# AdaLN block: long-convolution mixer, gated MLP, two-expert feed-forward

A Trainium2 kernel in raw Bass, and a series of changes to it. Each change is traced through the code, then its result is given.

Phase 1 walks the tokens in groups of 512 with lagged steps: the vector and GpSimd engines normalise `res` in place, the scalar engine squares, scales and evacuates, and the tensor engine transposes and projects into PSUM banks. The results are kept as `x2T` and as three bf16 parts in `xv`, which a loop of Toeplitz matmuls convolves with a filter summed from exponential decays. Phase 3 then runs the output projection, the gated MLP and the two-expert feed-forward with the mixer of one group beside the feed-forward of the group before it. Early setup data such as `raw_sb`, `wmod_sb`, `filt` and `mod_sb` lies inside `x2T` and `y_all` (the same bytes as `xv`) until those are filled. Every order between engines and DMAs comes from named semaphores, in `S` and `toep_in`, with cumulative counts, and from program order on each queue.

## The inputs

The reference program's inputs, by name, type and shape:

~~~text
L0_attn_u: float32 [32, 256, 128]
L0_attn_pre_norm_w: float32 [128]
L0_attn_in_proj_w: float32 [384, 128]
L0_attn_short_w: float32 [384, 1, 3]
L0_attn_short_b: float32 [384]
L0_attn_log_poles: float32 [128, 16, 1]
L0_attn_residues: float32 [128, 16]
L0_attn_D_skip: float32 [128]
L0_attn_out_proj_w: float32 [128, 128]
L0_attn_post_norm_w: float32 [128]
L0_attn_l1_w: float32 [336, 128]
L0_attn_l2_w: float32 [336, 128]
L0_attn_l3_w: float32 [128, 336]
L0_ffn_gate_w: float32 [2, 128]
L0_ffn_w1: float32 [2, 128, 512]
L0_ffn_b1: float32 [2, 512]
L0_ffn_w2: float32 [2, 512, 128]
L0_ffn_b2: float32 [2, 128]
L0_ffn_sw1: float32 [128, 512]
L0_ffn_sb1: float32 [512]
L0_ffn_sw2: float32 [512, 128]
L0_ffn_sb2: float32 [128]
L0_c: float32 [32, 128]
L0_wmod: float32 [128, 768]
~~~

## The kernel

This version passes the check below.

~~~python
from contextlib import ExitStack
import concourse.bass as bass
from concourse import mybir
F32 = mybir.dt.float32
F32R = mybir.dt.float32r
BF16 = mybir.dt.bfloat16
ALU = mybir.AluOpType
ACT = mybir.ActivationFunctionType
ds = bass.ds
P = 128
LN_EPS = 1e-5
RMS_EPS = 1e-6
TILES = 4
GT = TILES * P
def pack_columns(widths):
    at, out = 0, {}
    for name, w in widths:
        out[name] = (at, at + w)
        at += w
    return out, at
def setup_columns(batch, poles, length):
    return pack_columns([("cT", batch), ("residues", poles), ("log_poles", poles), ("d_skip", 1),
                         ("short_w", 9), ("short_b", 3), ("pre_w", 1), ("post_w", 1), ("gate", 2),
                         ("ident", P), ("time", length)])
def weight_columns(hidden):
    return pack_columns([("out", P), ("down", 3 * hidden), ("up_b", 3 * hidden // P)])
def split_columns(ff, hidden):
    return pack_columns([("l1", ff), ("l2", ff), ("up", 3 * hidden), ("gate", P)])
def adaln_block(nc, x, setup, wmod, win, weights, raw, l3w, rows, out, batch, length, poles, ff, hidden):
    TOK = batch * length
    NG = TOK // GT
    NT = TOK // P
    SEQ = GT // length
    FFC = 3
    FW = ff // FFC
    UP = 3 * hidden // P
    CG = 8
    NCG = P // CG
    PARTS = 3
    REG = PARTS * CG * NT
    HW = 3 * P
    SLOTS = 4
    assert length == 2 * P and ff % FFC == 0 and FW <= P and NCG % SLOTS == 0
    sc, setup_w = setup_columns(batch, poles, length)
    wc, weights_w = weight_columns(hidden)
    fc, split_w = split_columns(ff, hidden)
    raw_w = split_w - P
    MOD = 7
    with ExitStack() as ctx:
        def sb(name, shape, dt=F32):
            return ctx.enter_context(nc.sbuf_tensor(name, shape, dt))
        def sem(name):
            return ctx.enter_context(nc.semaphore(name))
        bank = [ctx.enter_context(nc.psum_tensor(f"bank{i}", [P, 512], F32)) for i in range(8)]
        filt_dram = nc.dram_tensor("filter_parts", [P, PARTS * HW], BF16)
        mod_dram = nc.dram_tensor("modulation", [batch, MOD * P], F32)
        cst = sb("cst", [P, setup_w - length])
        w_sb = sb("w_sb", [P, weights_w])
        l3_sb = sb("l3_sb", [FW, FFC * P])
        w_hi = sb("w_hi", [P, split_w], F32R)
        w_lo = sb("w_lo", [P, split_w], F32R)
        res = sb("res", [P, TOK])
        x2T = sb("x2T", [P, TOK])
        xv = sb("xv", [P, NCG * REG], BF16)
        y_all = xv[:, :].bitcast(F32)
        toep_w = CG * PARTS * 2 * P
        stats = sb("stats", [P, TILES * 6])
        mv = sb("mv", [P, TILES * 2])
        rstd = sb("rstd", [P, TILES])
        sumsq = sb("sumsq", [P, TILES])
        rms = sb("rms", [P, TILES])
        half = sb("half", [P, TILES])
        gate_diff = sb("gate_diff", [P, 1])
        with ExitStack() as early:
            def sb1(name, width, dt=F32):
                return early.enter_context(nc.sbuf_tensor(name, [P, width], dt))
            toep = sb1("toep", SLOTS * toep_w, BF16)
            win_x1 = sb1("win_x1", P)
            win_taps = sb1("win_taps", 6 * P)
            silu_c = sb1("silu_c", batch)
            mod1 = sb1("mod1", SEQ * 2 * P)
            hT = [sb1(f"hT{i}", GT) for i in range(2)]
            hnorm, acc1, accv, xvT, rest = (sb1(n, GT) for n in ("hnorm", "acc1", "accv", "xvT", "rest"))
        hid = sb("hid", [P, UP * GT])
        mlp = sb("mlp", [FW, FFC * GT])
        yx, y2, yc, xin, ffo, cent2 = (sb(n, [P, GT]) for n in ("yx", "y2", "yc", "xin", "ffo", "cent2"))
        znorm = hn2 = yx
        zT, h2T, h2T1, h2T0 = ([sb(f"{n}_{h}", [P, GT], F32R) for h in ("hi", "lo")] for n in ("zT", "h2T", "h2T1", "h2T0"))
        mod3 = sb("mod3", [P, SEQ * 4 * P])
        modg = sb("modg", [P, SEQ * P])
        junk2 = sb("junk2", [P, GT], BF16)
        def C(name):
            return cst[:, sc[name][0]:sc[name][1]]
        def W(name):
            return w_sb[:, wc[name][0]:wc[name][1]]
        ident = C("ident")
        P1_LAG = 4
        wmod_at = TOK - raw_w - 6 * P
        filt_at = wmod_at - 3 * length - PARTS * HW // 2
        filt, filt_r, time = (x2T[:, filt_at + i * length:filt_at + (i + 1) * length] for i in range(3))
        filt_p = x2T[:, wmod_at - PARTS * HW // 2:wmod_at].bitcast(BF16)
        assert filt_at >= GT
        decay = [y_all[:, i * length:(i + 1) * length] for i in range(poles)]
        mod_at = poles * length
        mod_sb = y_all[0:batch, mod_at:mod_at + MOD * P]
        bias2 = y_all[0:batch, mod_at + MOD * P:mod_at + (MOD + 3) * P]
        sign = y_all[0:batch, mod_at + (MOD + 3) * P:mod_at + (MOD + 5) * P]
        taps_row = y_all[:, mod_at + (MOD + 5) * P:mod_at + (MOD + 11) * P]
        win_sb = y_all[:, mod_at + (MOD + 11) * P:mod_at + (MOD + 14) * P]
        raw_sb = x2T[:, TOK - raw_w:TOK]
        wmod_sb = x2T[:, TOK - raw_w - 6 * P:TOK - raw_w]
        names = """setup_in time_in wmod_in win_in raw_in w_in x_in0 x_in1 x_in2 rows_in mod_out filt_out silu mod_mm mod_a mod_b mod_c mod_ready
        half_set decay_done filt_acc filt_zero filt_sum filt_d filt_1 filt_2 filt_3 filt_ready win_scaled w_hi_s w_lo_s gate_set
        mod1_in bn1 mvar1 veps1 rstd1_s cent_s h_s sumsq1_s meps1 rms1_s hnorm_s trh hT_s z_s zx2_s acc_s x2_s tap1 conv_s
        xvT_s trx xv1_s rest_s xv2_s rest_free
        conv_mm y_act y_dve
        yc_s trY yx_s up_mm up_act up_dve outp y2_s sumsq2 meps2 rms2 znorm_s trZ zT_hi zT_lo l3_mm xu_g xu_s ag_s xn_s
        bn2 mvar2 veps2 rstd2_s cent2_s h2_s trH h2T_hi h2T_lo router x1_s x0_s down_mm down_free addb fin
        xin_in mod3_in modg_in stored""".split()
        S = {n: sem(n) for n in names}
        toep_in = [sem(f"toep_in{i}") for i in range(SLOTS)]
        passed = {str(e.engine): sem(f"passed{i}") for i, e in enumerate((nc.scalar, nc.vector, nc.gpsimd))}
        block = ctx.enter_context(nc.Block())
        x_tok = x.rearrange("(t p) c -> p t c", p=P)
        xin3 = xin[:, :].rearrange("p (t c) -> p t c", c=P)
        out_tok = out.rearrange("(t p) c -> p t c", p=P)
        res3 = res[:, :].rearrange("p (t c) -> p t c", c=P)
        def hold(engine, name, value):
            engine.wait_ge(S[name], value)
            engine.sem_inc(passed[str(engine.engine)], 1)
        def tok(s, j):
            return res[:, ds(s * GT + j * P, P)]
        def group(s):
            return res[:, ds(s * GT, GT)]
        def by_channel(ap):
            return ap.rearrange("p (j g c) -> p g c j", j=TILES, c=CG)
        def packed(ap):
            return ap.rearrange("p (g c j) -> p g c j", j=TILES, c=CG)
        def xv_part(n, s):
            v = xv[:, :].rearrange("p (g q) -> p g q", q=REG)[:, :, n * CG * NT:(n + 1) * CG * NT]
            return v.rearrange("p g (c t) -> p g c t", t=NT)[:, :, :, ds(s * TILES, TILES)]
        def y_group(s):
            v = y_all.rearrange("p (g q) -> p g q", q=REG // 2)[:, :, 0:CG * NT]
            return v.rearrange("p g (c t) -> p g c t", t=NT)[:, :, :, ds(s * TILES, TILES)]
        def mod_rows(first, count, s):
            v = mod_dram.ap()[ds(s * SEQ, SEQ), first * P:(first + count) * P]
            return bass.AP(tensor=v.tensor, offset=v.offset, ap=[[0, P]] + [list(d) for d in v.ap])
        def mod_tile(t, row, rows, b):
            at = (b * rows + row) * P
            return t[:, at:at + P]
        def per_sequence(t, row, rows):
            v = t[:, :].rearrange("p (b r c) -> p b r c", b=SEQ, r=rows)[:, :, row:row + 1, :]
            return v.to_broadcast([P, SEQ, TILES // SEQ, P])
        def tiles(ap):
            return ap.rearrange("p (b q c) -> p b q c", b=SEQ, c=P)
        def phase1(engine, step, setup_part=None):
            for s in range(P1_LAG):
                step(s, s % 2)
                if setup_part:
                    setup_part(s)
            with engine.Fori(P1_LAG // 2, NG // 2) as h:
                step(h * 2, 0, True)
                step(h * 2 + 1, 1, True)
            for s in range(NG, NG + P1_LAG):
                step(s, s % 2)
        def z_bank(n, odd_step, lag):
            return bank[(1, 5)[(odd_step + lag) % 2] + n]
        def has(s, g_lag, loop):
            return loop or 0 <= s - g_lag < NG
        def phase3(engine, step):
            step(0, True, False)
            with engine.Fori(1, NG) as s:
                step(s, True, True)
            step(NG, False, True)
        KS = UP + 2 * FFC
        UB = bank[4:8]
        def up_filled(s, k):
            return s * KS - UP + k + 1
        def up_emptied(s, k):
            return s * (KS // 2) - UP // 2 + k // 2 + 1
        @block.sync
        def _(sp):
            def row_copies(dst, first, count, partitions):
                src = bass.AP(tensor=rows.tensor, offset=first * P, ap=[[0, partitions], [1, count * P]])
                sp.dma_start(dst, src).then_inc(S["rows_in"], 16)
            sp.dma_start(cst[:, :], setup[:, 0:setup_w - length]).then_inc(S["setup_in"], 16)
            sp.dma_start(wmod_sb, wmod).then_inc(S["wmod_in"], 16)
            sp.dma_start(time, setup[:, setup_w - length:]).then_inc(S["time_in"], 16)
            row_copies(bias2, 0, 3, batch)
            row_copies(taps_row, 3, 6, P)
            sp.dma_start(win_sb, win).then_inc(S["win_in"], 16)
            sp.dma_start(res3[:, 0:P1_LAG * TILES, :], x_tok[:, 0:P1_LAG * TILES, :]).then_inc(S["x_in0"], 16)
            sp.dma_start(raw_sb, raw).then_inc(S["raw_in"], 16)
            sp.wait_ge(S["mod_ready"], 1)
            sp.dma_start(mod_dram.ap(), mod_sb).then_inc(S["mod_out"], 16)
            sp.wait_ge(S["mod_out"], 16)
            sp.dma_start(mod1[:, :], mod_rows(0, 2, 0)).then_inc(S["mod1_in"], 16)
            def load_x(first, end, done):
                tiles_of = slice(first * TILES, end * TILES)
                sp.dma_start(res3[:, tiles_of, :], x_tok[:, tiles_of, :]).then_inc(S[done], 16)
            def load_mod1(s):
                sp.wait_ge(S["h_s"], s)
                sp.dma_start(mod1[:, :], mod_rows(0, 2, s)).then_inc(S["mod1_in"], 16)
            load_x(P1_LAG, 2 * P1_LAG, "x_in1")
            load_mod1(1)
            load_x(2 * P1_LAG, NG, "x_in2")
            load_mod1(2)
            sp.dma_start(w_sb[:, :], weights).then_inc(S["w_in"], 16)
            sp.dma_start(l3_sb[:, :], l3w).then_inc(S["w_in"], 16)
            sp.wait_ge(S["filt_ready"], 1)
            sp.dma_start(filt_dram.ap(), filt_p).then_inc(S["filt_out"], 16)
            load_mod1(3)
            sp.wait_ge(S["filt_out"], 16)
            def load_toeplitz(cg, slot):
                src = filt_dram.ap()[ds(cg * CG, CG), 0:1]
                rows = bass.AP(tensor=src.tensor, offset=src.offset, ap=[[1, P], [HW, CG * PARTS], [1, 2 * P]])
                dst = toep[:, slot * toep_w:(slot + 1) * toep_w].rearrange("p (r k) -> p r k", k=2 * P)
                sp.dma_start(dst, rows).then_inc(toep_in[slot], 16)
            for slot in range(SLOTS):
                load_mod1(P1_LAG + slot)
                load_toeplitz(slot, slot)
            with sp.Fori(P1_LAG + SLOTS, NG) as s:
                load_mod1(s)
            with sp.Fori(1, NCG // SLOTS) as r:
                for slot in range(SLOTS):
                    sp.wait_ge(S["conv_mm"], (r - 1) * SLOTS + slot + 1)
                    load_toeplitz(r * SLOTS + slot, slot)
            sp.wait_ge(S["conv_mm"], NCG)
            sp.dma_start(xin3, x_tok[:, 0:TILES, :]).then_inc(S["xin_in"], 16)
            sp.dma_start(mod3[:, :], mod_rows(2, 4, 0)).then_inc(S["mod3_in"], 16)
            def step(s, mixer, ffn, last=False):
                if mixer and not last:
                    sp.wait_ge(S["xn_s"], s + 1)
                    sp.dma_start(xin3, x_tok[:, ds((s + 1) * TILES, TILES), :]).then_inc(S["xin_in"], 16)
                    sp.wait_ge(S["addb"], s + 1)
                    sp.dma_start(mod3[:, :], mod_rows(2, 4, s + 1)).then_inc(S["mod3_in"], 16)
                if ffn:
                    sp.wait_ge(S["fin"], s)
                    sp.dma_start(out_tok[:, ds((s - 1) * TILES, TILES), :], res3[:, ds((s - 1) * TILES, TILES), :]).then_inc(S["stored"], 16)
                if mixer:
                    if ffn:
                        sp.wait_ge(S["down_free"], s + 1)
                    sp.dma_start(modg[:, :], mod_rows(6, 1, s)).then_inc(S["modg_in"], 16)
            step(0, True, False)
            with sp.Fori(1, NG - 1) as s:
                step(s, True, True)
            step(NG - 1, True, True, last=True)
            step(NG, False, True)
            sp.wait_ge(S["stored"], 16 * NG)
        @block.scalar
        def _(act):
            act.wait_ge(S["setup_in"], 16)
            act.activation(silu_c[:, :], C("cT"), ACT.Silu).then_inc(S["silu"], 1)
            act.wait_ge(S["time_in"], 16)
            for n in range(poles):
                lp = C("log_poles")[:, n:n + 1]
                act.activation(decay[n], time, ACT.Exp, scale=lp).then_inc(S["decay_done"], 1)
            act.wait_ge(S["raw_in"], 16)
            l12, ups = slice(0, 2 * ff), slice(2 * ff, raw_w)
            act.activation(w_hi[:, l12], raw_sb[:, l12], ACT.Copy, scale=C("post_w"))
            act.activation(w_hi[:, ups], raw_sb[:, ups], ACT.Copy)
            act.wait_ge(S["gate_set"], 1)
            act.activation(w_hi[:, raw_w:], ident, ACT.Identity, scale=0.0, bias=gate_diff[:, :]).then_inc(S["w_hi_s"], 1)
            def step(s, odd, loop=False):
                if has(s, 2, loop):
                    hold(act, "rms1_s", s - 1)
                    if has(s, 3, loop):
                        hold(act, "trh", s - 2)
                    for j in range(TILES):
                        i = act.activation(hnorm[:, j * P:(j + 1) * P], tok(s - 2, j), ACT.Copy, scale=rms[:, j:j + 1])
                    i.then_inc(S["hnorm_s"], 1)
                if has(s, 2, loop):
                    act.wait_ge(S["trh"], s - 1)
                    act.activation(hT[odd][:, :], bank[0][:, :], ACT.Copy).then_inc(S["hT_s"], 1)
                if has(s, 1, loop):
                    hold(act, "h_s", s)
                    for j in range(TILES):
                        i = act.activation(bank[7][:, j * P:(j + 1) * P], tok(s - 1, j), ACT.Square, accum_out=sumsq[:, j:j + 1])
                    i.then_inc(S["sumsq1_s"], 1)
                if has(s, 3, loop):
                    for n, (k, dst, scale) in enumerate(((1, acc1, C("short_w")[:, 5:6]), (2, accv, 1.0))):
                        hold(act, "z_s", (s - 3) * 2 + n + 1)
                        if has(s, 4, loop):
                            hold(act, "xvT_s", s - 3)
                        act.activation(dst[:, :], z_bank(n, odd, 3)[:, :], ACT.Identity, scale=scale,
                                       bias=C("short_b")[:, k:k + 1]).then_inc(S["acc_s"], 1)
                if has(s, 3, loop):
                    hold(act, "zx2_s", s - 2)
                    act.activation(x2T[:, ds((s - 3) * GT, GT)], bank[3][:, :], ACT.Identity,
                                   bias=C("short_b")[:, 0:1]).then_inc(S["x2_s"], 1)
                if has(s, 4, loop):
                    hold(act, "trx", s - 3)
                    act.activation(xv_part(0, s - 4), by_channel(bank[4][:, :]), ACT.Copy).then_inc(S["xv1_s"], 1)
            def setup_part(s):
                if s == P1_LAG - 1:
                    act.wait_ge(S["mod_out"], 16)
                    act.wait_ge(S["filt_out"], 16)
                    act.wait_ge(S["win_scaled"], 1)
                    act.wait_ge(S["w_lo_s"], 1)
            phase1(act, step, setup_part)
            def put(cg, b):
                hold(act, "conv_mm", cg + 1)
                act.activation(y_all[:, ds(cg * (REG // 2), CG * NT)], bank[4 + b][:, :], ACT.Copy).then_inc(S["y_act"], 1)
            act.sem_inc(S["y_act"], 1)
            with act.Fori(0, NCG // SLOTS) as r:
                for b in range(0, SLOTS, 2):
                    put(r * SLOTS + b, b)
            def relu(s, k):
                act.wait_ge(S["up_mm"], up_filled(s, k))
                act.activation(hid[:, k * GT:(k + 1) * GT], UB[k % 4][:, :], ACT.Relu,
                               bias=W("up_b")[:, k:k + 1]).then_inc(S["up_act"], 1)
            def step3(s, mixer, ffn):
                if ffn:
                    relu(s, 0)
                    relu(s, 2)
                if mixer:
                    act.wait_ge(S["y2_s"], s + 1)
                    for j in range(TILES):
                        i = act.activation(junk2[:, j * P:(j + 1) * P], y2[:, j * P:(j + 1) * P], ACT.Square, accum_out=sumsq[:, j:j + 1])
                    i.then_inc(S["sumsq2"], 1)
                if ffn:
                    relu(s, 4)
                    relu(s, 6)
                if mixer:
                    act.wait_ge(S["rms2"], s + 1)
                    for j in range(TILES):
                        i = act.activation(znorm[:, j * P:(j + 1) * P], y2[:, j * P:(j + 1) * P], ACT.Copy, scale=rms[:, j:j + 1])
                    i.then_inc(S["znorm_s"], 1)
                if ffn:
                    relu(s, 8)
                if mixer:
                    act.wait_ge(S["trZ"], s + 1)
                    act.activation(zT[0][:, :], bank[1][:, :], ACT.Copy).then_inc(S["zT_hi"], 1)
                if ffn:
                    relu(s, 10)
                if mixer:
                    for n in range(FFC):
                        k = UP + 2 * n
                        act.wait_ge(S["up_mm"], up_filled(s, k))
                        act.activation(mlp[:, n * GT:(n + 1) * GT], UB[k % 4][0:FW, :], ACT.Gelu_apprx_tanh).then_inc(S["up_act"], 1)
                    act.wait_ge(S["trH"], s + 1)
                    act.activation(h2T[0][:, :], bank[1][:, :], ACT.Copy).then_inc(S["h2T_hi"], 1)
            phase3(act, step3)
        @block.vector
        def _(dve):
            dve.wait_ge(S["setup_in"], 16)
            dve.tensor_tensor(gate_diff[:, :], C("gate")[:, 1:2], C("gate")[:, 0:1], ALU.subtract).then_inc(S["gate_set"], 1)
            dve.wait_ge(S["mod_mm"], 1)
            m = bank[5][0:batch, :]
            m2 = bank[6][0:batch, 0:2 * P]
            def row(n, count=1):
                return mod_sb[:, n * P:(n + count) * P]
            dve.wait_ge(S["rows_in"], 32)
            dve.tensor_scalar(row(0), m[:, P:2 * P], 1.0, None, ALU.add)
            dve.tensor_copy(row(1), m[:, 0:P])
            dve.tensor_scalar(row(3), m2[:, 0:P], 1.0, None, ALU.add)
            dve.tensor_copy(row(4), m[:, 3 * P:4 * P])
            dve.tensor_scalar(sign[:, 0:P], m[:, 2 * P:3 * P], 0.0, 2.0, ALU.is_ge, ALU.mult)
            dve.tensor_scalar(sign[:, P:2 * P], m2[:, P:2 * P], 0.0, 2.0, ALU.is_ge, ALU.mult)
            dve.tensor_copy(row(2), m[:, 2 * P:3 * P])
            dve.tensor_copy(row(6), m2[:, P:2 * P])
            dve.tensor_tensor(bias2[:, 0:P], bias2[:, 0:P], bias2[:, P:2 * P], ALU.add).then_inc(S["mod_a"], 1)
            dve.wait_ge(S["mod_a"], 1)
            dve.tensor_tensor(bias2[:, 0:P], bias2[:, 0:P], bias2[:, 2 * P:3 * P], ALU.add)
            dve.tensor_scalar(sign, sign, -1.0, None, ALU.add)
            for n in (2, 6):
                i = dve.scalar_tensor_tensor(row(n), row(n), -1.0, row(n), ALU.mult, ALU.max)
            i.then_inc(S["mod_b"], 1)
            dve.wait_ge(S["mod_b"], 1)
            for n, at_s in ((2, 0), (6, P)):
                i = dve.scalar_tensor_tensor(row(n), row(n), 0.25, sign[:, at_s:at_s + P], ALU.max, ALU.mult)
            i.then_inc(S["mod_c"], 1)
            dve.wait_ge(S["mod_c"], 1)
            dve.tensor_tensor(row(5), row(6), bias2[:, 0:P], ALU.mult).then_inc(S["mod_ready"], 1)
            acc = (filt, filt_r)
            for n in range(poles):
                dve.wait_ge(S["decay_done"], n + 1)
                r = C("residues")[:, n:n + 1]
                if n < 2:
                    dve.tensor_scalar(acc[n], decay[n], r, None, ALU.mult).then_inc(S["filt_acc"], 1)
                else:
                    dve.wait_ge(S["filt_acc"], n - 1)
                    dve.scalar_tensor_tensor(acc[n % 2], decay[n], r, acc[n % 2], ALU.mult, ALU.add).then_inc(S["filt_acc"], 1)
            dve.wait_ge(S["filt_acc"], poles)
            dve.tensor_tensor(filt, filt, filt_r, ALU.add).then_inc(S["filt_sum"], 1)
            dve.wait_ge(S["filt_sum"], 1)
            dve.tensor_tensor(filt[:, 0:1], filt[:, 0:1], C("d_skip"), ALU.add).then_inc(S["filt_d"], 1)
            def scale_win():
                dve.wait_ge(S["win_in"], 16)
                dve.wait_ge(S["rows_in"], 32)
                dve.tensor_scalar(win_x1[:, :], win_sb[:, P:2 * P], C("pre_w"), None, ALU.mult)
                for k in range(3):
                    for n, at_w in enumerate((0, 2 * P)):
                        at = (3 * n + k) * P
                        i = dve.scalar_tensor_tensor(win_taps[:, at:at + P], win_sb[:, at_w:at_w + P], C("pre_w"), taps_row[:, at:at + P],
                                                     ALU.mult, ALU.mult)
                i.then_inc(S["win_scaled"], 1)
            def split_filter():
                taps = [filt_p[:, n * HW + P - 1:n * HW + P - 1 + length] for n in range(PARTS)]
                dve.wait_ge(S["filt_zero"], 1)
                dve.wait_ge(S["filt_d"], 1)
                dve.tensor_copy(taps[0], filt).then_inc(S["filt_1"], 1)
                dve.wait_ge(S["filt_1"], 1)
                dve.tensor_tensor(filt_r, filt, taps[0], ALU.subtract).then_inc(S["filt_2"], 1)
                dve.wait_ge(S["filt_2"], 1)
                dve.tensor_copy(taps[1], filt_r).then_inc(S["filt_3"], 1)
                dve.wait_ge(S["filt_3"], 1)
                dve.tensor_tensor(taps[2], filt_r, taps[1], ALU.subtract).then_inc(S["filt_ready"], 1)
            high = w_hi[:, :].bitcast(F32)
            def split_weights():
                dve.wait_ge(S["w_hi_s"], 1)
                dve.scalar_tensor_tensor(w_lo[:, 0:2 * ff], raw_sb[:, 0:2 * ff], C("post_w"), high[:, 0:2 * ff], ALU.mult, ALU.subtract)
                dve.scalar_tensor_tensor(w_lo[:, raw_w:], high[:, raw_w:], -1.0, gate_diff[:, :].to_broadcast([P, P]), ALU.mult, ALU.add)
                dve.tensor_tensor(w_lo[:, 2 * ff:raw_w], raw_sb[:, 2 * ff:], high[:, 2 * ff:raw_w], ALU.subtract).then_inc(S["w_lo_s"], 1)
            def normalise(s, dst, cent, rows, scale_row, shift_row, tag, rstd_tag):
                for j in range(TILES):
                    i = dve.scalar_tensor_tensor(cent(j), tok(s, j), mv[:, 2 * j:2 * j + 1],
                                                 mod_tile(rows, scale_row[0], scale_row[1], j * P // length),
                                                 ALU.subtract, ALU.mult)
                i.then_inc(S[tag], 1)
                dve.wait_ge(S[tag], s + 1)
                dve.wait_ge(S[rstd_tag], s + 1)
                for j in range(TILES):
                    i = dve.scalar_tensor_tensor(dst(j), cent(j), rstd[:, j:j + 1],
                                                 mod_tile(rows, shift_row[0], shift_row[1], j * P // length),
                                                 ALU.mult, ALU.add)
                return i
            def statistics(s, bn, mvar):
                for j in range(TILES):
                    i = dve.bn_stats(stats[:, 6 * j:6 * j + 6], tok(s, j))
                i.then_inc(S[bn], 1)
                hold(dve, bn, s + 1)
                for j in range(TILES):
                    i = dve.bn_aggr(mv[:, 2 * j:2 * j + 2], stats[:, 6 * j:6 * j + 6])
                i.then_inc(S[mvar], 1)
                dve.wait_ge(S[mvar], s + 1)
            def step(s, odd, loop=False):
                if has(s, 0, loop):
                    dve.wait_ge(S["x_in0"], 16)
                    if loop:
                        dve.wait_ge(S["x_in1"], 16)
                        dve.wait_ge(S["x_in2"], 16)
                    statistics(s, "bn1", "mvar1")
                if has(s, 3, loop):
                    def tap(lag):
                        v = acc1[:, :].rearrange("p (b t) -> p b t", t=length)[:, :, lag:length]
                        z = z_bank(0, odd, 3)[:, :].rearrange("p (b t) -> p b t", t=length)[:, :, 0:length - lag]
                        return dve.scalar_tensor_tensor(v, z, C("short_w")[:, 5 - lag:6 - lag], v, ALU.mult, ALU.add)
                    dve.wait_ge(S["acc_s"], (s - 3) * 2 + 1)
                    tap(1).then_inc(S["tap1"], 1)
                    dve.wait_ge(S["tap1"], s - 2)
                    tap(2).then_inc(S["conv_s"], 1)
                if has(s, 4, loop):
                    dve.wait_ge(S["xv1_s"], s - 3)
                    dve.wait_ge(S["rest_free"], s - 3)
                    dve.tensor_tensor(packed(rest[:, :]), by_channel(bank[4][:, :]), xv_part(0, s - 4),
                                      ALU.subtract).then_inc(S["rest_s"], 1)
                if has(s, 0, loop):
                    dve.wait_ge(S["mod1_in"], (s + 1) * 16)
                    normalise(s, lambda j: tok(s, j), lambda j: tok(s, j), mod1, (0, 2), (1, 2), "cent_s", "rstd1_s").then_inc(S["h_s"], 1)
            dve.sem_inc(S["rest_s"], 1)
            def setup_part(s):
                if s < 3:
                    (scale_win, split_filter, split_weights)[s]()
            phase1(dve, step, setup_part)
            def put(cg, b):
                dve.wait_ge(S["conv_mm"], cg + 1)
                dve.tensor_copy(y_all[:, ds(cg * (REG // 2), CG * NT)], bank[4 + b][:, :]).then_inc(S["y_dve"], 1)
            dve.sem_inc(S["y_dve"], 1)
            with dve.Fori(0, NCG // SLOTS) as r:
                for b in range(1, SLOTS, 2):
                    put(r * SLOTS + b, b)
            def relu(s, k):
                dve.wait_ge(S["up_mm"], up_filled(s, k))
                dve.tensor_scalar(hid[:, k * GT:(k + 1) * GT], UB[k % 4][:, :], W("up_b")[:, k:k + 1], 0.0,
                                  ALU.add, ALU.max).then_inc(S["up_dve"], 1)
            def low_part(parts, src, done):
                dve.tensor_tensor(parts[1][:, :], src, parts[0][:, :].bitcast(F32), ALU.subtract).then_inc(S[done], 1)
            def step3(s, mixer, ffn):
                if mixer:
                    dve.wait_ge(S["trY"], s + 1)
                    dve.tensor_tensor(yx[:, :], bank[0][:, :], x2T[:, ds(s * GT, GT)], ALU.mult).then_inc(S["yx_s"], 1)
                if ffn:
                    dve.wait_ge(S["router"], s)
                    for h in range(2):
                        i = dve.scalar_tensor_tensor(h2T1[h][:, :], bank[2][:, :], 0.0, h2T[h][:, :].bitcast(F32), ALU.is_gt, ALU.mult)
                    i.then_inc(S["x1_s"], 1)
                    relu(s, 1)
                if mixer:
                    dve.wait_ge(S["outp"], s + 1)
                    dve.tensor_tensor(y2[:, :], bank[2][:, :], group(s), ALU.add).then_inc(S["y2_s"], 1)
                if ffn:
                    for k in (3, 5, 7, 9):
                        relu(s, k)
                if mixer:
                    dve.wait_ge(S["zT_hi"], s + 1)
                    low_part(zT, bank[1][:, :], "zT_lo")
                if ffn:
                    relu(s, 11)
                if mixer:
                    for n in range(FFC):
                        k = UP + 2 * n + 1
                        dve.wait_ge(S["up_mm"], up_filled(s, k))
                        dve.wait_ge(S["up_act"], up_emptied(s, k - 1))
                        m = mlp[:, n * GT:(n + 1) * GT]
                        dve.tensor_tensor(m, UB[k % 4][0:FW, :], m, ALU.mult).then_inc(S["up_dve"], 1)
                    dve.wait_ge(S["l3_mm"], s + 1)
                    dve.wait_ge(S["xu_s"], s + 1)
                    dve.tensor_tensor(tiles(y2[:, :]), tiles(bank[2][:, :]), per_sequence(mod3, 0, 4), ALU.mult).then_inc(S["ag_s"], 1)
                    dve.wait_ge(S["ag_s"], s + 1)
                    dve.tensor_tensor(group(s), y2[:, :], xin[:, :], ALU.add).then_inc(S["xn_s"], 1)
                    hold(dve, "xn_s", s + 1)
                    statistics(s, "bn2", "mvar2")
                    normalise(s, lambda j: hn2[:, j * P:(j + 1) * P], lambda j: cent2[:, j * P:(j + 1) * P], mod3, (1, 4), (2, 4), "cent2_s", "rstd2_s").then_inc(S["h2_s"], 1)
                if mixer:
                    dve.wait_ge(S["h2T_hi"], s + 1)
                    low_part(h2T, bank[1][:, :], "h2T_lo")
                if ffn:
                    dve.wait_ge(S["down_mm"], s)
                    dve.wait_ge(S["modg_in"], s * 16)
                    dve.tensor_tensor(tiles(ffo[:, :]), tiles(bank[3][:, :]), per_sequence(modg, 0, 1), ALU.mult).then_inc(S["down_free"], 1)
            dve.sem_inc(S["down_free"], 1)
            phase3(dve, step3)
        @block.gpsimd
        def _(pool):
            pool.sem_inc(S["rest_free"], 1)
            pool.memset(filt_p, 0.0).then_inc(S["filt_zero"], 1)
            pool.memset(half[:, :], -0.5).then_inc(S["half_set"], 1)
            pool.wait_ge(S["half_set"], 1)
            pool.wait_ge(S["mod_out"], 16)
            def inverse_root(dst, src, mul, eps, mid, done, n):
                pool.tensor_scalar(dst, src, mul, eps, ALU.mult, ALU.add).then_inc(S[mid], 1)
                pool.wait_ge(S[mid], n)
                pool.tensor_tensor(dst, dst, half[:, :], ALU.pow).then_inc(S[done], 1)
            var = mv[:, :].rearrange("p (j k) -> p j k", k=2)[:, :, 1]
            def step(s, odd, loop=False):
                if has(s, 0, loop):
                    hold(pool, "mvar1", s + 1)
                    if has(s, 1, loop):
                        hold(pool, "h_s", s)
                    inverse_root(rstd[:, :], var, 1.0, LN_EPS, "veps1", "rstd1_s", s + 1)
                if has(s, 1, loop):
                    hold(pool, "sumsq1_s", s)
                    if has(s, 2, loop):
                        hold(pool, "hnorm_s", s - 1)
                    inverse_root(rms[:, :], sumsq[:, :], 1.0 / P, RMS_EPS, "meps1", "rms1_s", s)
                if has(s, 3, loop):
                    pool.wait_ge(S["conv_s"], s - 2)
                    pool.wait_ge(S["acc_s"], (s - 2) * 2)
                    if has(s, 4, loop):
                        pool.wait_ge(S["trx"], s - 3)
                    a, v, dst = (t[:, :].rearrange("p (j t) -> p j t", t=P) for t in (acc1, accv, xvT))
                    pool.tensor_tensor(dst[:, :, ::-1], a, v, ALU.mult).then_inc(S["xvT_s"], 1)
                if has(s, 4, loop):
                    pool.wait_ge(S["rest_s"], s - 2)
                    pool.tensor_copy(xv_part(1, s - 4), packed(rest[:, :])).then_inc(S["xv2_s"], 1)
                    pool.wait_ge(S["xv2_s"], s - 3)
                    pool.tensor_tensor(xv_part(2, s - 4), packed(rest[:, :]), xv_part(1, s - 4), ALU.subtract).then_inc(S["rest_free"], 1)
            phase1(pool, step)
            def copy_y(s):
                pool.tensor_copy(by_channel(yc[:, :]), y_group(s)).then_inc(S["yc_s"], 1)
            pool.wait_ge(S["y_act"], NCG // 2 + 1)
            pool.wait_ge(S["y_dve"], NCG // 2 + 1)
            copy_y(0)
            def finish(g):
                pool.wait_ge(S["down_free"], g + 2)
                pool.wait_ge(S["addb"], g + 1)
                pool.tensor_tensor(group(g), group(g), ffo[:, :], ALU.add).then_inc(S["fin"], 1)
            def step3(s, mixer, ffn, done=False, last=False):
                if ffn:
                    pool.wait_ge(S["x1_s"], s)
                    for h in range(2):
                        i = pool.tensor_tensor(h2T0[h][:, :], h2T[h][:, :].bitcast(F32), h2T1[h][:, :].bitcast(F32), ALU.subtract)
                    i.then_inc(S["x0_s"], 1)
                if done:
                    finish(s - 2)
                if mixer:
                    hold(pool, "sumsq2", s + 1)
                    inverse_root(rms[:, :], sumsq[:, :], 1.0 / P, RMS_EPS, "meps2", "rms2", s + 1)
                    pool.wait_ge(S["mod3_in"], (s + 1) * 16)
                    pool.wait_ge(S["xin_in"], (s + 1) * 16)
                    pool.tensor_tensor(tiles(cent2[:, :]), tiles(y2[:, :]), per_sequence(mod3, 0, 4), ALU.mult).then_inc(S["xu_g"], 1)
                    pool.wait_ge(S["xu_g"], s + 1)
                    pool.tensor_tensor(xin[:, :], xin[:, :], cent2[:, :], ALU.add).then_inc(S["xu_s"], 1)
                    if not last:
                        pool.wait_ge(S["trY"], s + 1)
                        copy_y(s + 1)
                    hold(pool, "mvar2", s + 1)
                    inverse_root(rstd[:, :], var, 1.0, LN_EPS, "veps2", "rstd2_s", s + 1)
                    pool.wait_ge(S["h2_s"], s + 1)
                    for j in range(TILES):
                        i = pool.tensor_tensor(tok(s, j), tok(s, j), mod_tile(mod3, 3, 4, j * P // length), ALU.add)
                    i.then_inc(S["addb"], 1)
            step3(0, True, False)
            step3(1, True, True)
            with pool.Fori(2, NG - 1) as s:
                step3(s, True, True, done=True)
            step3(NG - 1, True, True, done=True, last=True)
            step3(NG, False, True, done=True)
            finish(NG - 1)
        @block.tensor
        def _(pe):
            pe.wait_ge(S["silu"], 1)
            pe.wait_ge(S["wmod_in"], 16)
            pe.matmul(bank[5][0:batch, :], silu_c[:, :], wmod_sb[:, 0:512], start=True, stop=True)
            pe.matmul(bank[6][0:batch, 0:256], silu_c[:, :], wmod_sb[:, 512:768], start=True, stop=True).then_inc(S["mod_mm"], 1)
            pe.wait_ge(S["win_scaled"], 1)
            def transposes(dst, src):
                for j in range(TILES):
                    i = pe.transpose(dst[:, j * P:(j + 1) * P], src[:, j * P:(j + 1) * P], ident)
                return i
            def by_sequence(ap):
                return ap.rearrange("p (b t) -> p b t", t=length)
            def with_taps(dst, h, first):
                for lag in range(3):
                    at = (first + 2 - lag) * P
                    i = pe.matmul(by_sequence(dst[:, :])[:, :, lag:], win_taps[:, at:at + P],
                                  by_sequence(h[:, :])[:, :, 0:length - lag], start=lag == 0, stop=lag == 2,
                                  skip_group_check=True)
                return i
            def step(s, odd, loop=False):
                if has(s, 2, loop):
                    pe.wait_ge(S["hnorm_s"], s - 1)
                    if has(s, 3, loop):
                        pe.wait_ge(S["hT_s"], s - 2)
                    transposes(bank[0], hnorm).then_inc(S["trh"], 1)
                if has(s, 4, loop):
                    pe.wait_ge(S["xvT_s"], s - 3)
                    pe.wait_ge(S["rest_s"], s - 3)
                    transposes(bank[4], xvT).then_inc(S["trx"], 1)
                if has(s, 3, loop):
                    if has(s, 4, loop):
                        pe.wait_ge(S["x2_s"], s - 3)
                    with_taps(bank[3], hT[1 - odd], 0).then_inc(S["zx2_s"], 1)
                if has(s, 2, loop):
                    pe.wait_ge(S["hT_s"], s - 1)
                    if has(s, 4, loop):
                        pe.wait_ge(S["conv_s"], s - 3)
                    pe.matmul(z_bank(0, odd, 2)[:, :], win_x1[:, :], hT[odd][:, :], start=True, stop=True).then_inc(S["z_s"], 1)
                    if has(s, 4, loop):
                        pe.wait_ge(S["acc_s"], (s - 3) * 2)
                    with_taps(z_bank(1, odd, 2), hT[odd], 3).then_inc(S["z_s"], 1)
            phase1(pe, step)
            pe.wait_ge(S["rest_free"], NG + 1)
            with pe.Fori(0, NCG // SLOTS) as r:
                for slot in range(SLOTS):
                    pe.wait_ge(toep_in[slot], (r + 1) * 16)
                    if slot % 2 == 0:
                        pe.wait_ge(S["y_act"], r * 2 + slot // 2 + 1)
                    else:
                        pe.wait_ge(S["y_dve"], r * 2 + slot // 2 + 1)
                    dst = bank[4 + slot][:, :].rearrange("p (c b h) -> p c b h", c=CG, h=2)
                    for c in range(CG):
                        T = toep[:, slot * toep_w + c * PARTS * 2 * P:slot * toep_w + (c + 1) * PARTS * 2 * P]
                        first = True
                        for part_t in range(PARTS):
                            for part_x in range(PARTS - part_t):
                                at_x = (r * SLOTS + slot) * REG + part_x * CG * NT + c * NT
                                last = part_t == PARTS - 1
                                rows = xv[:, ds(at_x, NT)].rearrange("p (b h) -> p b h", h=2)
                                t0 = part_t * 2 * P
                                pe.matmul(dst[:, c, :, :], T[:, t0:t0 + P], rows, start=first, stop=False,
                                          skip_group_check=True)
                                i = pe.matmul(dst[:, c, :, 1], T[:, t0 + P:t0 + 2 * P], rows[:, :, 0], start=False,
                                              stop=last, skip_group_check=True)
                                first = False
                    i.then_inc(S["conv_mm"], 1)
            pe.wait_ge(S["w_lo_s"], 1)
            pe.wait_ge(S["w_in"], 32)
            def up_free(s, k):
                before = (s, k - 4) if k >= 4 else (s - 1, KS - 2 + k if k < 2 else KS - 6 + k)
                if isinstance(s, int) and s == 0 and k - 4 < UP:
                    return
                pe.wait_ge(S["up_act" if k % 2 == 0 else "up_dve"], up_emptied(*before))
            def split_matmul(dst, column, width, src):
                for w, x, first, last in ((w_hi, src[0], True, False), (w_hi, src[1], False, False), (w_lo, src[0], False, True)):
                    i = pe.matmul(dst, w[:, column:column + width], x[:, :], start=first, stop=last)
                return i
            def up(s, k, src):
                up_free(s, k)
                split_matmul(UB[k % 4][:, :], fc["up"][0] + k * P, P, src).then_inc(S["up_mm"], 1)
            def down(tile, chunks, done=False):
                for n in chunks:
                    i = pe.matmul(bank[3][:, tile * P:(tile + 1) * P], hid[:, n * GT + tile * P:n * GT + (tile + 1) * P],
                                  W("down")[:, n * P:(n + 1) * P], start=n == 0, stop=n == UP - 1)
                if done:
                    i.then_inc(S["down_mm"], 1)
            def step3(s, mixer, ffn):
                if mixer:
                    pe.wait_ge(S["yc_s"], s + 1)
                    transposes(bank[0], yc).then_inc(S["trY"], 1)
                if ffn:
                    pe.wait_ge(S["h2T_hi"], s)
                    pe.wait_ge(S["h2T_lo"], s)
                    split_matmul(bank[2][:, :], fc["gate"][0], P, h2T).then_inc(S["router"], 1)
                    for k in range(0, 3):
                        up(s, k, h2T)
                    pe.wait_ge(S["x1_s"], s)
                if mixer:
                    pe.wait_ge(S["yx_s"], s + 1)
                    for j in range(TILES):
                        i = pe.matmul(bank[2][:, j * P:(j + 1) * P], yx[:, j * P:(j + 1) * P], W("out"), start=True, stop=True)
                    i.then_inc(S["outp"], 1)
                if ffn:
                    up(s, 3, h2T)
                    for k in range(4, 8):
                        up(s, k, h2T1)
                    pe.wait_ge(S["x0_s"], s)
                    for k in range(8, 10):
                        up(s, k, h2T0)
                if ffn:
                    for k in range(10, 12):
                        up(s, k, h2T0)
                if mixer:
                    pe.wait_ge(S["znorm_s"], s + 1)
                    transposes(bank[1], znorm).then_inc(S["trZ"], 1)
                if ffn:
                    pe.wait_ge(S["down_free"], s)
                    pe.wait_ge(S["up_act"], up_emptied(s, 6))
                    pe.wait_ge(S["up_dve"], up_emptied(s, 7))
                    down(0, range(0, 7))
                if mixer:
                    pe.wait_ge(S["zT_hi"], s + 1)
                    pe.wait_ge(S["zT_lo"], s + 1)
                    for k in range(UP, KS):
                        n, name = (k - UP) // 2, ("l1", "l2")[(k - UP) % 2]
                        up_free(s, k)
                        split_matmul(UB[k % 4][0:FW, :], fc[name][0] + n * FW, FW, zT).then_inc(S["up_mm"], 1)
                if ffn:
                    pe.wait_ge(S["up_act"], up_emptied(s, UP - 2))
                    pe.wait_ge(S["up_dve"], up_emptied(s, UP - 1))
                    down(0, range(7, UP))
                    down(1, range(0, 2))
                if mixer:
                    pe.wait_ge(S["up_dve"], up_emptied(s, KS - 1))
                    for j in range(TILES):
                        for n in range(FFC):
                            i = pe.matmul(bank[2][:, j * P:(j + 1) * P], mlp[:, n * GT + j * P:n * GT + (j + 1) * P],
                                          l3_sb[:, n * P:(n + 1) * P], start=n == 0, stop=n == FFC - 1)
                    i.then_inc(S["l3_mm"], 1)
                if ffn:
                    down(1, range(2, UP))
                    down(2, range(UP))
                    down(3, range(0, 6))
                if mixer:
                    pe.wait_ge(S["h2_s"], s + 1)
                    transposes(bank[1], hn2).then_inc(S["trH"], 1)
                if ffn:
                    down(3, range(6, UP), done=True)
            phase3(pe, step3)
def kernel(**inputs):
    import numpy as np
    import concourse.bacc as bacc
    from concourse.bass_utils import run_bass_kernel_spmd
    a = {k.removeprefix("L0_"): np.asarray(v) for k, v in inputs.items()}
    u = a["attn_u"]
    batch, length, d = u.shape
    poles, ff, hidden = a["attn_residues"].shape[1], a["attn_l1_w"].shape[0], a["ffn_sw1"].shape[1]
    f = np.float32
    def chunks(w, rows):
        return w.reshape(-1, rows, w.shape[-1]).transpose(1, 0, 2).reshape(rows, -1)
    setup = np.concatenate([
        a["c"].T, a["attn_residues"], a["attn_log_poles"][:, :, 0], a["attn_D_skip"][:, None],
        chunks(a["attn_short_w"][:, 0, :], d), a["attn_short_b"].reshape(3, d).T, a["attn_pre_norm_w"][:, None],
        a["attn_post_norm_w"][:, None], a["ffn_gate_w"].T, np.eye(d, dtype=f),
        np.broadcast_to(np.arange(length, dtype=f), (d, length))], axis=1)
    downs = [a["ffn_sw2"], a["ffn_w2"][1], a["ffn_w2"][0]]
    up_b = [a["ffn_sb1"], a["ffn_b1"][1], a["ffn_b1"][0]]
    arrays = {
        "x": u.reshape(batch * length, d), "setup": setup, "wmod": a["wmod"], "win": a["attn_in_proj_w"].T,
        "weights": np.concatenate([a["attn_out_proj_w"].T] + [chunks(w, P) for w in downs]
                                  + [b.reshape(-1, P).T for b in up_b], axis=1),
        "raw": np.concatenate([a["attn_l1_w"].T, a["attn_l2_w"].T, a["ffn_sw1"], a["ffn_w1"][1], a["ffn_w1"][0]], axis=1),
        "l3w": chunks(a["attn_l3_w"].T, ff // 3),
        "rows": np.concatenate([a["ffn_b2"].reshape(-1), a["ffn_sb2"], a["attn_short_w"][:d, 0, :].T.reshape(-1),
                                a["attn_short_w"][2 * d:, 0, :].T.reshape(-1)]),
    }
    arrays = {k: np.ascontiguousarray(v) for k, v in arrays.items()}
    nc = bacc.Bacc("TRN2", target_bir_lowering=False, num_devices=1)
    aps = {k: nc.dram_tensor(k, v.shape, mybir.dt.from_np(v.dtype), kind="ExternalInput").ap() for k, v in arrays.items()}
    out = nc.dram_tensor("out", (batch * length, d), F32, kind="ExternalOutput").ap()
    adaln_block(nc, *(aps[k] for k in ("x", "setup", "wmod", "win", "weights", "raw", "l3w", "rows")), out,
                batch, length, poles, ff, hidden)
    r = run_bass_kernel_spmd(nc, [arrays], core_ids=[0])
    return r.results[0]["out"].reshape(batch, length, d)
~~~

## The check

Each version is built for the chip and then run in the instruction-level simulator with its race detector on. The run must end, and the outputs must be finite and agree with the reference within bounds. A version can fail by a data race (a PSUM bank conflict among them), a semaphore race, a deadlock, NaN or inf, wrong values, a read of memory that it has not written, or a refusal by the build. The simulator fills memory that was never written with NaN and refuses most reads of bytes that still belong to an earlier tile.

## Change 1, to the kernel above

~~~diff
--- before.py
+++ after.py
@@ -95,13 +95,14 @@
             return w_sb[:, wc[name][0]:wc[name][1]]
         ident = C("ident")
         P1_LAG = 4
+        DECAYS = 8
         wmod_at = TOK - raw_w - 6 * P
-        filt_at = wmod_at - 3 * length - PARTS * HW // 2
-        filt, filt_r, time = (x2T[:, filt_at + i * length:filt_at + (i + 1) * length] for i in range(3))
+        filt_at = wmod_at - (DECAYS + 3) * length - PARTS * HW // 2
+        decay = [x2T[:, filt_at + i * length:filt_at + (i + 1) * length] for i in range(DECAYS)]
+        filt, filt_r, time = (x2T[:, filt_at + i * length:filt_at + (i + 1) * length] for i in range(DECAYS, DECAYS + 3))
         filt_p = x2T[:, wmod_at - PARTS * HW // 2:wmod_at].bitcast(BF16)
         assert filt_at >= GT
-        decay = [y_all[:, i * length:(i + 1) * length] for i in range(poles)]
-        mod_at = poles * length
+        mod_at = 0
         mod_sb = y_all[0:batch, mod_at:mod_at + MOD * P]
         bias2 = y_all[0:batch, mod_at + MOD * P:mod_at + (MOD + 3) * P]
         sign = y_all[0:batch, mod_at + (MOD + 3) * P:mod_at + (MOD + 5) * P]
@@ -110,7 +111,7 @@
         raw_sb = x2T[:, TOK - raw_w:TOK]
         wmod_sb = x2T[:, TOK - raw_w - 6 * P:TOK - raw_w]
         names = """setup_in time_in wmod_in win_in raw_in w_in x_in0 x_in1 x_in2 rows_in mod_out filt_out silu mod_mm mod_a mod_b mod_c mod_ready
-        half_set decay_done filt_acc filt_zero filt_sum filt_d filt_1 filt_2 filt_3 filt_ready win_scaled w_hi_s w_lo_s gate_set
+        half_set decay_done filt_acc filt_zero filt_d filt_1 filt_2 filt_3 filt_ready win_scaled w_hi_s w_lo_s gate_set
         mod1_in bn1 mvar1 veps1 rstd1_s cent_s h_s sumsq1_s meps1 rms1_s hnorm_s trh hT_s z_s zx2_s acc_s x2_s tap1 conv_s
         xvT_s trx xv1_s rest_s xv2_s rest_free
         conv_mm y_act y_dve
@@ -253,8 +254,10 @@
             act.activation(silu_c[:, :], C("cT"), ACT.Silu).then_inc(S["silu"], 1)
             act.wait_ge(S["time_in"], 16)
             for n in range(poles):
+                if n >= DECAYS:
+                    act.wait_ge(S["filt_acc"], n - DECAYS + 1)
                 lp = C("log_poles")[:, n:n + 1]
-                act.activation(decay[n], time, ACT.Exp, scale=lp).then_inc(S["decay_done"], 1)
+                act.activation(decay[n % DECAYS], time, ACT.Exp, scale=lp).then_inc(S["decay_done"], 1)
             act.wait_ge(S["raw_in"], 16)
             l12, ups = slice(0, 2 * ff), slice(2 * ff, raw_w)
             act.activation(w_hi[:, l12], raw_sb[:, l12], ACT.Copy, scale=C("post_w"))
@@ -372,18 +375,15 @@
             i.then_inc(S["mod_c"], 1)
             dve.wait_ge(S["mod_c"], 1)
             dve.tensor_tensor(row(5), row(6), bias2[:, 0:P], ALU.mult).then_inc(S["mod_ready"], 1)
-            acc = (filt, filt_r)
             for n in range(poles):
                 dve.wait_ge(S["decay_done"], n + 1)
                 r = C("residues")[:, n:n + 1]
-                if n < 2:
-                    dve.tensor_scalar(acc[n], decay[n], r, None, ALU.mult).then_inc(S["filt_acc"], 1)
+                if n == 0:
+                    dve.tensor_scalar(filt, decay[0], r, None, ALU.mult).then_inc(S["filt_acc"], 1)
                 else:
-                    dve.wait_ge(S["filt_acc"], n - 1)
-                    dve.scalar_tensor_tensor(acc[n % 2], decay[n], r, acc[n % 2], ALU.mult, ALU.add).then_inc(S["filt_acc"], 1)
+                    dve.wait_ge(S["filt_acc"], n)
+                    dve.scalar_tensor_tensor(filt, decay[n % DECAYS], r, filt, ALU.mult, ALU.add).then_inc(S["filt_acc"], 1)
             dve.wait_ge(S["filt_acc"], poles)
-            dve.tensor_tensor(filt, filt, filt_r, ALU.add).then_inc(S["filt_sum"], 1)
-            dve.wait_ge(S["filt_sum"], 1)
             dve.tensor_tensor(filt[:, 0:1], filt[:, 0:1], C("d_skip"), ALU.add).then_inc(S["filt_d"], 1)
             def scale_win():
                 dve.wait_ge(S["win_in"], 16)
@@ -407,10 +407,11 @@
                 dve.wait_ge(S["filt_3"], 1)
                 dve.tensor_tensor(taps[2], filt_r, taps[1], ALU.subtract).then_inc(S["filt_ready"], 1)
             high = w_hi[:, :].bitcast(F32)
-            def split_weights():
+            def split_mlp_weights():
                 dve.wait_ge(S["w_hi_s"], 1)
                 dve.scalar_tensor_tensor(w_lo[:, 0:2 * ff], raw_sb[:, 0:2 * ff], C("post_w"), high[:, 0:2 * ff], ALU.mult, ALU.subtract)
                 dve.scalar_tensor_tensor(w_lo[:, raw_w:], high[:, raw_w:], -1.0, gate_diff[:, :].to_broadcast([P, P]), ALU.mult, ALU.add)
+            def split_ffn_weights():
                 dve.tensor_tensor(w_lo[:, 2 * ff:raw_w], raw_sb[:, 2 * ff:], high[:, 2 * ff:raw_w], ALU.subtract).then_inc(S["w_lo_s"], 1)
             def normalise(s, dst, cent, rows, scale_row, shift_row, tag, rstd_tag):
                 for j in range(TILES):
@@ -459,10 +460,7 @@
                     dve.wait_ge(S["mod1_in"], (s + 1) * 16)
                     normalise(s, lambda j: tok(s, j), lambda j: tok(s, j), mod1, (0, 2), (1, 2), "cent_s", "rstd1_s").then_inc(S["h_s"], 1)
             dve.sem_inc(S["rest_s"], 1)
-            def setup_part(s):
-                if s < 3:
-                    (scale_win, split_filter, split_weights)[s]()
-            phase1(dve, step, setup_part)
+            phase1(dve, step, lambda s: (scale_win, split_filter, split_mlp_weights, split_ffn_weights)[s]())
             def put(cg, b):
                 dve.wait_ge(S["conv_mm"], cg + 1)
                 dve.tensor_copy(y_all[:, ds(cg * (REG // 2), CG * NT)], bank[4 + b][:, :]).then_inc(S["y_dve"], 1)
~~~

The change moves the decay buffers from `y_all` into an eight-slot ring in `x2T`, sums the poles into `filt` alone, and splits the weight split over two setup parts. Two things are to be checked: whether each `decay` slot is rewritten only after its accumulation has read it, and whether the setup regions of `x2T` and `y_all` are overwritten only after their last reads.

For `n` from 8 up, the scalar engine writes `decay[n % DECAYS]` after `act.wait_ge(S["filt_acc"], n - DECAYS + 1)`. That slot last held pole `n - 8`, whose accumulation makes increment `n - 7` of `filt_acc`, which is the awaited count. The vector engine waits for `decay_done` at `n + 1` before it reads the slot and for `filt_acc` at `n` before it reads `filt` again. Each slot is therefore reused only after its read, and the single sum is ordered.

In `x2T` the setup data starts at `filt_at`, and `assert filt_at >= GT` keeps it clear of group 0, the only group scalar `step(3)` writes. `setup_part(3)` then waits for `mod_out`, `filt_out`, `win_scaled` and `w_lo_s`, ahead of group 1 and of the first `xv_part` write. These counts follow the last reads of `mod_sb`, `wmod_sb`, `filt_p`, the decays, `win_sb`, `taps_row` and `raw_sb`. GpSimd's `xv_part` writes follow `rest_s`, which follows `xv1_s`.

`w_lo_s` now comes after vector `step(3)`. That step waits directly on the scalar engine only for `acc_s` at 1, made before the scalar wait, and its waits on SP and GpSimd need no scalar result later than scalar `step(2)`, so no circle arises.

Verdict: it passes the check.

Result: the version passed the check.

## Change 2, on top of change 1

~~~diff
--- before.py
+++ after.py
@@ -110,7 +110,7 @@
         win_sb = y_all[:, mod_at + (MOD + 11) * P:mod_at + (MOD + 14) * P]
         raw_sb = x2T[:, TOK - raw_w:TOK]
         wmod_sb = x2T[:, TOK - raw_w - 6 * P:TOK - raw_w]
-        names = """setup_in time_in wmod_in win_in raw_in w_in x_in0 x_in1 x_in2 rows_in mod_out filt_out silu mod_mm mod_a mod_b mod_c mod_ready
+        names = """setup_in time_in wmod_in win_in raw_in w_in x_in0 x_in1 rows_in mod_out filt_out silu mod_mm mod_a mod_b mod_c mod_ready
         half_set decay_done filt_acc filt_zero filt_d filt_1 filt_2 filt_3 filt_ready win_scaled w_hi_s w_lo_s gate_set
         mod1_in bn1 mvar1 veps1 rstd1_s cent_s h_s sumsq1_s meps1 rms1_s hnorm_s trh hT_s z_s zx2_s acc_s x2_s tap1 conv_s
         xvT_s trx xv1_s rest_s xv2_s rest_free
@@ -196,15 +196,15 @@
             sp.dma_start(mod_dram.ap(), mod_sb).then_inc(S["mod_out"], 16)
             sp.wait_ge(S["mod_out"], 16)
             sp.dma_start(mod1[:, :], mod_rows(0, 2, 0)).then_inc(S["mod1_in"], 16)
-            def load_x(first, end, done):
+            def load_x(first, end):
                 tiles_of = slice(first * TILES, end * TILES)
-                sp.dma_start(res3[:, tiles_of, :], x_tok[:, tiles_of, :]).then_inc(S[done], 16)
+                sp.dma_start(res3[:, tiles_of, :], x_tok[:, tiles_of, :]).then_inc(S["x_in1"], 16)
             def load_mod1(s):
                 sp.wait_ge(S["h_s"], s)
                 sp.dma_start(mod1[:, :], mod_rows(0, 2, s)).then_inc(S["mod1_in"], 16)
-            load_x(P1_LAG, 2 * P1_LAG, "x_in1")
+            load_x(P1_LAG, 2 * P1_LAG)
             load_mod1(1)
-            load_x(2 * P1_LAG, NG, "x_in2")
+            load_x(2 * P1_LAG, NG)
             load_mod1(2)
             sp.dma_start(w_sb[:, :], weights).then_inc(S["w_in"], 16)
             sp.dma_start(l3_sb[:, :], l3w).then_inc(S["w_in"], 16)
@@ -440,7 +440,6 @@
                     dve.wait_ge(S["x_in0"], 16)
                     if loop:
                         dve.wait_ge(S["x_in1"], 16)
-                        dve.wait_ge(S["x_in2"], 16)
                     statistics(s, "bn1", "mvar1")
                 if has(s, 3, loop):
                     def tap(lag):
~~~

The change makes both later loads of `x` increment `x_in1`, and removes `x_in2` together with the vector engine's wait on it. Two things are to be checked: whether `x_in1` at 16 shows that the tiles of `res` about to be read have landed, and whether every other reader of `res` is ordered behind both loads.

`load_x(P1_LAG, 2 * P1_LAG)` fills groups 4 to 7 of `res`, `load_x(2 * P1_LAG, NG)` fills the rest, and each adds 16 to `x_in1`. Between them SP waits only for `h_s` at 1, never for the first load. The second load is issued before `load_mod1(2)`, which vector `step(2)` needs, so both have been issued when the vector engine enters its loop. Its wait there is `dve.wait_ge(S["x_in1"], 16)`. The Trainium skill's DMA page says that up to 16 engines finish independently and that two DMAs in flight on one semaphore can fill each other's count. A value of 16 can come from either load or from a mixture, so this wait does not identify the load it needs.

The scalar engine reads `tok(s - 1, j)` behind `h_s`, and later readers stand behind further counts that descend from the same vector wait. Nothing waits for `x_in1` at 32. That is a second fault: from `s` = 8 on, `statistics` reads groups of the second load behind a count one load can supply. The ambiguous wait already stands at `s` = 4, so it is met first.

Verdict: it fails with a semaphore race.

Result: the version failed with a semaphore race.

~~~text
SemaphoreRace: DVE (I-3218) waits for semaphore $107 x_in1 >= 16, which can be met by SP (I-64) (incremented it to 16) and also by SP (I-67) (incremented it to 32): on hardware the wait may pass after either.
~~~

## Change 3, on top of change 1

~~~diff
--- before.py
+++ after.py
@@ -254,10 +254,10 @@
             act.activation(silu_c[:, :], C("cT"), ACT.Silu).then_inc(S["silu"], 1)
             act.wait_ge(S["time_in"], 16)
             for n in range(poles):
-                if n >= DECAYS:
-                    act.wait_ge(S["filt_acc"], n - DECAYS + 1)
+                if n >= 4:
+                    act.wait_ge(S["filt_acc"], n - 3)
                 lp = C("log_poles")[:, n:n + 1]
-                act.activation(decay[n % DECAYS], time, ACT.Exp, scale=lp).then_inc(S["decay_done"], 1)
+                act.activation(decay[n % 4], time, ACT.Exp, scale=lp).then_inc(S["decay_done"], 1)
             act.wait_ge(S["raw_in"], 16)
             l12, ups = slice(0, 2 * ff), slice(2 * ff, raw_w)
             act.activation(w_hi[:, l12], raw_sb[:, l12], ACT.Copy, scale=C("post_w"))
@@ -294,13 +294,7 @@
                 if has(s, 4, loop):
                     hold(act, "trx", s - 3)
                     act.activation(xv_part(0, s - 4), by_channel(bank[4][:, :]), ACT.Copy).then_inc(S["xv1_s"], 1)
-            def setup_part(s):
-                if s == P1_LAG - 1:
-                    act.wait_ge(S["mod_out"], 16)
-                    act.wait_ge(S["filt_out"], 16)
-                    act.wait_ge(S["win_scaled"], 1)
-                    act.wait_ge(S["w_lo_s"], 1)
-            phase1(act, step, setup_part)
+            phase1(act, step)
             def put(cg, b):
                 hold(act, "conv_mm", cg + 1)
                 act.activation(y_all[:, ds(cg * (REG // 2), CG * NT)], bank[4 + b][:, :], ACT.Copy).then_inc(S["y_act"], 1)
~~~

The change has the scalar engine write the decays into four slots with an earlier `filt_acc` wait, and removes its `setup_part` waits from `phase1`. Two things are to be checked: whether the vector engine reads for each pole the `decay` slot written for it, and whether scalar writes through `xv_part` and to `x2T` still follow the last reads of the setup data there.

The scalar engine now writes pole `n` into `decay[n % 4]`, waiting from `n` = 4 on for `filt_acc` at `n - 3`, the increment of pole `n - 4`. The vector engine still reads `decay[n % DECAYS]` with `DECAYS = 8`. Poles 0 to 3 agree. Pole 4 goes into `decay[0]` and raises `decay_done` to 5; the vector engine passes its wait for 5 and reads `decay[4]`, columns `filt_at + 1024` to `filt_at + 1279` of `x2T`. No load or memset covers these columns, since `time`, `filt_p`, `wmod_sb` and `raw_sb` lie above them. Scalar group writes need `h_s`, which the vector engine makes only after this pole loop. The read therefore meets bytes that were never written, and on a chip the sum would miss pole 4's decay.

The removed waits are covered otherwise. The first `xv_part` write and group 1 of `x2T` come at `s` = 4, behind `h_s` at 4, which follows `mod_out`, `scale_win` and the pole loop. `filt_p` and `raw_sb` start above column 3300, past group 1, and `h_s` at 5 follows `filt_out` and `split_ffn_weights`.

Verdict: it reads memory that it has not written, or goes out of bounds.

Result: the version read memory that it had not written, or went out of bounds.

~~~text
RuntimeError: Attempt to read data for sbuf tensor x2T (id: 12) accessed memory that's uninitialized
~~~
